# A change to a kernel

A Trainium2 kernel in raw Bass. Each change is traced through the code before it is run; then its result is given, and at the end why.

## The inputs

From the reference program:

~~~python
kernel_name = 'mk_seq_postln_d1_jaxref_r8_d5901f'
_drawn_inputs = setup_inputs
def setup_inputs(seed: int=0):
    np.random.seed(seed)
    _w = jnp.asarray
    def _L0_attn_setup():
        import jax, jax.numpy as jnp
        import numpy as np
        import math
        B, T, C = (2, 256, 256)
        NH, L = (16, 128)
        key = jax.random.key(seed)
        ks = jax.random.split(key, 7)
        s = 0.02
        return {'x': jax.random.normal(ks[0], (B, T, C), dtype=jnp.float32), 'W_lat': jax.random.normal(ks[1], (C, L), dtype=jnp.float32) * s, 'b_lat': jnp.zeros((L,), dtype=jnp.float32), 'W_d': jax.random.normal(ks[2], (C, NH * L), dtype=jnp.float32) * s, 'b_d': jnp.zeros((NH * L,), dtype=jnp.float32), 'W_proj': jax.random.normal(ks[3], (NH * L, C), dtype=jnp.float32) * s, 'b_proj': jnp.zeros((C,), dtype=jnp.float32)}
    _L0_attn_in = _L0_attn_setup()
    def _L0_ffn_setup():
        import jax, jax.numpy as jnp
        import numpy as np
        B, S, D, DFF = (4, 512, 256, 1024)
        CAPACITY_FACTOR = 0.5
        K = int(CAPACITY_FACTOR * S)
        key = jax.random.key(seed)
        ks = jax.random.split(key, 5)
        hidden_states = jax.random.normal(ks[0], (B, S, D), dtype=jnp.float32)
        router_weight = jax.random.normal(ks[1], (D,), dtype=jnp.float32) * 0.02
        router_bias = jnp.zeros((1,), dtype=jnp.float32)
        w1 = jax.random.normal(ks[2], (D, DFF), dtype=jnp.float32) * (1.0 / np.sqrt(D))
        b1 = jnp.zeros((DFF,), dtype=jnp.float32)
        w2 = jax.random.normal(ks[3], (DFF, D), dtype=jnp.float32) * (1.0 / np.sqrt(DFF))
        b2 = jnp.zeros((D,), dtype=jnp.float32)
        return {'hidden_states': hidden_states, 'router_weight': router_weight, 'router_bias': router_bias, 'w1': w1, 'b1': b1, 'w2': w2, 'b2': b2}
    _L0_ffn_in = _L0_ffn_setup()
    _d = {'L0_attn_x': _L0_attn_in['x'], 'L0_attn_W_lat': _L0_attn_in['W_lat'], 'L0_attn_b_lat': _L0_attn_in['b_lat'], 'L0_attn_W_d': _L0_attn_in['W_d'], 'L0_attn_b_d': _L0_attn_in['b_d'], 'L0_attn_W_proj': _L0_attn_in['W_proj'], 'L0_attn_b_proj': _L0_attn_in['b_proj'], 'L0_ffn_router_weight': _L0_ffn_in['router_weight'], 'L0_ffn_router_bias': _L0_ffn_in['router_bias'], 'L0_ffn_w1': _L0_ffn_in['w1'], 'L0_ffn_b1': _L0_ffn_in['b1'], 'L0_ffn_w2': _L0_ffn_in['w2'], 'L0_ffn_b2': _L0_ffn_in['b2']}
    _x0 = _d['L0_attn_x']
    _d['L0_attn_x'] = jax.random.normal(jax.random.fold_in(jax.random.key(seed), 1), (2, 512, 256), dtype=_x0.dtype)
    del _x0
    return _d
def setup_inputs(seed=0):
    import zlib
    import numpy as np
    out = dict(_drawn_inputs(seed))
    spreads = {'L0_attn_b_lat': (0.0, 0.1),
     'L0_attn_b_d': (0.0, 2.0),
     'L0_attn_b_proj': (0.0, 0.1),
     'L0_ffn_b1': (0.0, 0.596),
     'L0_ffn_b2': (0.0, 0.411)}
    factors = {'L0_attn_W_d': 6.639}
    for name, (base, spread) in spreads.items():
        noise = np.random.default_rng([zlib.crc32(name.encode()), seed]).standard_normal(out[name].shape)
        drawn = base * np.exp(spread * noise) if base else spread * noise
        out[name] = jnp.asarray(drawn.astype(out[name].dtype))
    for name, factor in factors.items():
        out[name] = (out[name] * factor).astype(out[name].dtype)
    return out
~~~

## The kernel

This version passes the check below. Parts that the changes do not touch are left out, as marked.

~~~python
import math
from contextlib import ExitStack
import concourse.bass as bass
from concourse import mybir
F32 = mybir.dt.float32
F32R = mybir.dt.float32r
BF16 = mybir.dt.bfloat16
ACT = mybir.ActivationFunctionType
ALU = mybir.AluOpType
AX_X = mybir.AxisListType.X
P = 128
BATCH, SEQ, DIM = 2, 512, 256
HEADS, LAT = 16, 128
FFN = 1024
KEEP = SEQ // 2
TILES = SEQ // P
CH = DIM // P
FCH = FFN // P
RCH = KEEP // P
UNITS = BATCH * HEADS
SCALE = 1.0 / math.sqrt(LAT)
EPS = 1e-5
MASKED = -1.0e38
# ... lines 24 to 31 stand in the diff
        def sb(name, shape, dt=F32, stack=top):
            return stack.enter_context(nc.sbuf_tensor(name, shape, dt))
        def sem(name):
            return top.enter_context(nc.semaphore(name))
        x1 = sb("x1", [P, BATCH * TILES, DIM])
        W2_AT = CH * FFN
        WF_COLS = W2_AT + FCH * DIM
# ... lines 39 to 44 left out
        earlier = sb("earlier", [P, P], BF16)
        iota_row = sb("iota_row", [P, KEEP])
        iota_col = sb("iota_col", [P, RCH])
        B_LAT, B_ONE, BIASES = HEADS, HEADS + 1, HEADS + 1 + FCH
        bias_rows = sb("bias_rows", [BIASES, P])
        bias_cols = sb("bias_cols", [P, BIASES])
# ... lines 51 to 57 left out
        sums = sb("sums", [P, 2, TILES])
        rinv = sb("rinv", [P, 2, TILES])
# ... lines 60 to 76 left out
        selT = sb("selT", [P, BATCH, RCH, SEQ], F32R)
        bank = [top.enter_context(nc.psum_tensor(f"bank{i}", [P, 512], F32)) for i in range(6)]
        ps_s3, ps_s2, ps_s10, ps_t0, ps_t1, ps_qy = bank
        ps_out = top.enter_context(nc.psum_tensor("ps_out", [P, TILES, DIM], F32))
        def sems(name):
            return [sem(f"{name}{b}") for b in range(BATCH)]
        x_in, wd_in, wp_in = sems("x_in"), sems("wd_in"), sems("wp_in")
        wlat_in, bias_in, rows_in, w1_in, w2_in = (sem(n) for n in ("wlat_in", "bias_in", "rows_in", "w1_in", "w2_in"))
        filled, ident_done, consts = sem("filled"), sem("ident_done"), sem("consts")
# ... lines 86 to 101 stand in the diff
            sems(n) for n in ("stats_done", "aggr_done", "var_done", "rstd_done", "ln_done"))
        dots_done, score_done, score_turned, score_row_done = (
            sems(n) for n in ("dots_done", "score_done", "score_turned", "score_row_done"))
# ... lines 105 to 110 left out
        hid_ready, gelu_done, hid_hi_done, hid_split = (
            sems(n) for n in ("hid_ready", "gelu_done", "hid_hi_done", "hid_split"))
        net_ready, net_hi_done, net_split = (
            sems(n) for n in ("net_ready", "net_hi_done", "net_split"))
        scattered, sum_done, stored = sems("scattered"), sems("sum_done"), sems("stored")
        def wait(eng, s, value):
            if not isinstance(value, int) or value > 0:
                eng.wait_ge(s, value)
        att = ExitStack()
        x_nat = sb("x_nat", [P, BATCH * TILES, DIM], F32, att)
        wlat_raw = sb("wlat_raw", [P, CH, LAT], F32, att)
        wlat_hi, wlat_lo = sb("wlat_hi", [P, CH, LAT], F32R, att), sb("wlat_lo", [P, CH, LAT], F32R, att)
        xT_hi = [sb(f"xT_hi{b}", [P, CH, SEQ], F32R, att) for b in range(BATCH)]
        xT_lo = [sb(f"xT_lo{b}", [P, CH, SEQ], F32R, att) for b in range(BATCH)]
# ... lines 125 to 142 stand in the diff
        xs_lo = sb("xs_lo", [P, BATCH, CH, KEEP], F32R)
        hid = sb("hid", [P, FCH, KEEP])
        gelu_first = sb("gelu_first", [P, 1])
        hid_hi = sb("hid_hi", [P, BATCH, FCH, KEEP], F32R)
        hid_lo = sb("hid_lo", [P, BATCH, FCH, KEEP], F32R)
        net_hi = sb("net_hi", [P, BATCH, RCH, DIM], F32R)
# ... lines 149 to 158 stand in the diff
            def live(self, k):
                return 0 <= self.fixed + k < UNITS
            def batch(self, k):
                return (self.fixed + k) // HEADS
            def place(self, k):
                return (self.fixed + k) % 2
            def use(self, k):
                return self.turn + (self.fixed + k) // 2
            def head(self, k):
# ... lines 168 to 170 left out
        def periods(eng, body):
            p = -1
            for first, times in LOOPS + [(LAST, 0)]:
                for q in range(p, first):
                    body(Period(q, q, 0))
                if times:
                    with eng.Fori(0, times) as i:
# ... lines 178 to 184 stand in the diff
        WF_PERIODS = [17, 18, 19, 20, 22, 23, 24, 25]
        WF_PART = WF_COLS // len(WF_PERIODS)
        def x1_of(b):
            return x1[:, b * TILES:(b + 1) * TILES, :]
        def hidden_bank(f):
            return (ps_s10, ps_s2, ps_qy, ps_s10)[f // 2][:, (f % 2) * KEEP:(f % 2 + 1) * KEEP]
        def net_bank(b, r):
            return ps_out[:, 2 * r + b, :]
        def chosen_bank(c):
            return (ps_s3, ps_s2)[c][:, 0:KEEP]
        ps_kT = ps_out[:, 0:2, :].rearrange("p a d -> p (a d)")
        ps_k = ps_out[:, 2:4, :].rearrange("p a d -> p (a d)")
        block = top.enter_context(nc.Block())
        @block.sync
        def _(sp):
            wd = W_d.rearrange("(c p) n -> p c n", p=P)
            def load_wd(unit, place, head, batch):
                wait(sp, wd_split, unit - 1)
                sp.dma_start(wd_raw[place][:], wd[:, :, bass.ds(head * LAT, LAT)]).then_inc(wd_in[place], 16)
            def load_wp(unit, place, head):
                wait(sp, wp_split, unit - 1)
                sp.dma_start(wp_raw[place][:], W_proj[bass.ds(head * LAT, LAT), :]).then_inc(wp_in[place], 16)
# ... lines 207 to 209 left out
            sp.dma_start(bias_rows[0:HEADS, :], b_d.rearrange("(h l) -> h l", l=LAT)).then_inc(bias_in, 16)
            sp.dma_start(bias_rows[B_LAT:B_LAT + 1, :], b_lat.rearrange("(a l) -> a l", a=1)).then_inc(bias_in, 16)
            sp.dma_start(bias_rows[B_ONE:B_ONE + FCH, :], b1.rearrange("(f l) -> f l", l=P)).then_inc(bias_in, 16)
# ... lines 213 to 216 left out
            for dst, src in ((bproj_all, b_proj), (b2_all, b2), (rw_all, router_w), (rb_all, router_b)):
                n = src.shape[0]
                sp.dma_start(dst[:], src.rearrange("(a n) -> a n", a=1).broadcast_to([P, n])).then_inc(rows_in, 16)
# ... lines 220 to 238 left out
        def _(pe):
            def product(dst, left, right, first=True, last=True, check=False):
                (lh, ll), (rh, rl) = left, right
                pe.matmul(dst, lh, rh, start=first, stop=False, skip_group_check=check)
                pe.matmul(dst, lh, rl, start=False, stop=False, skip_group_check=check)
                return pe.matmul(dst, ll, rh, start=False, stop=last, skip_group_check=check)
            def turn_x(b):
# ... lines 246 to 251 stand in the diff
                    last.then_inc(x_turned, 1)
            def project_k(b):
                pe.wait_ge(wlat_split, 1)
                if b:
                    pe.wait_ge(kT_done, b)
                for c in range(CH):
                    pe.wait_ge(x_split, CH * b + c + 1)
                    last = product(ps_kT, (wlat_hi[:, c, :], wlat_lo[:, c, :]),
                                   (xT_hi[b][:, c, :], xT_lo[b][:, c, :]), c == 0, c == CH - 1)
                last.then_inc(kT_ready, 1)
            def turn_k(b):
                pe.wait_ge(kT_done, b + 1)
                if b:
                    pe.wait_ge(k_split, b)
                for j in range(TILES):
                    last = pe.transpose(ps_k[:, j * P:(j + 1) * P], kT[b][:, j * P:(j + 1) * P], ident[:, :])
                last.then_inc(k_turned, 1)
            pe.wait_ge(ident_done, 1)
            turn_x(0)
            pe.wait_ge(bias_in, 48)
            pe.transpose(ps_s2[:, 0:BIASES], bias_rows[:, :], ident[0:BIASES, 0:BIASES]).then_inc(bias_turned, 1)
            project_k(0)
            pe.wait_ge(wd_split, 1)
            for c in range(CH):
                last = product(ps_qy[:, :], (wd_hi[0][:, c, :], wd_lo[0][:, c, :]),
# ... lines 277 to 304 stand in the diff
                wait(pe, pt_lo_done, p * 3 - (3, 4, 2)[n])
                if n == 1 and at.fixed - 1 in (AT_TURN, AT_RANK_ROW, AT_RANK):
                    pe.wait_ge({AT_TURN: score_row_done, AT_RANK_ROW: rank_row_done, AT_RANK: rank_done}[at.fixed - 1][0], 1)
                if at.fixed == 1 and n < CH:
                    pe.wait_ge(x_split, CH + n + 1)
                a = 0
                for i in tiles:
                    for j in range(i, TILES):
                        last = pe.transpose(dst[:, a:a + P], p_tile(s, j)[:, i * P:(i + 1) * P], ident[:, :])
                        a += P
                last.then_inc(pt_ready, 1)
            def queries(at):
                b, s = at.batch(1), at.place(1)
                wait(pe, wd_split, at.p + 2)
                wait(pe, y_lo_done, at.p - 1)
                for c in range(CH):
                    last = product(ps_qy[:, :], (wd_hi[s][:, c, :], wd_lo[s][:, c, :]),
                                   (xT_hi[b][:, c, :], xT_lo[b][:, c, :]), c == 0, c == CH - 1)
                last.then_inc(q_ready, 1)
            def project(at):
                b, s = at.batch(-2), at.place(-2)
                head = at.fixed - 2 - b * HEADS
                wait(pe, wp_split, at.p - 1)
                wait(pe, y_lo_done, at.p - 1)
                if head == 0:
                    if b:
                        pe.wait_ge(out_taken, 2 * b)
                    else:
                        pe.wait_ge(k_split, BATCH)
                        pe.wait_ge(kT_done, BATCH)
                for j in range(TILES):
                    t = slice(j * P, (j + 1) * P)
                    last = product(ps_out[:, j, :], (yT_hi[:, t], yT_lo[:, t]), (wp_hi[s][:, :], wp_lo[s][:, :]),
                                   head == 0 and j % 2 == 0, head == HEADS - 1, True)
                    if j == 1 and at.fixed == LAST - 1:
                        last.then_inc(proj_half, 1)
                last.then_inc(proj_done, 1)
            def values(at):
# ... lines 343 to 357 stand in the diff
                    last = pe.transpose(dst[:, j * P:(j + 1) * P], score[:, b, j:j + 1].to_broadcast([P, P]), ident[:, :])
                last.then_inc(score_turned[b], 1)
            def rank_cols(b, dst):
                pe.wait_ge(compared[b], 3 * TILES - 1)
                for j in range(TILES):
                    for i in range(TILES):
                        pe.matmul(dst[:, j:j + 1], beats[:, i, j * P:(j + 1) * P], ones_bf[:, 0:1],
                                  start=(i == 0), stop=False)
                    last = pe.matmul(dst[:, j:j + 1], ties[:, j, :], ones_bf[:, 0:1], start=False, stop=True)
                last.then_inc(rank_ready[b], 1)
            def rank_rows(b, dst):
                for j in range(TILES):
                    pe.matmul(dst[:, :], ones_bf[:, :], beats[:, j, :], start=(j == 0), stop=False)
                for j in range(TILES):
                    last = pe.matmul(dst[:, j * P:(j + 1) * P], ones_bf[:, :], ties[:, j, :], start=False,
                                     stop=(j == TILES - 1))
                last.then_inc(rank_row_ready[b], 1)
            def gather(b):
                pe.wait_ge(x1_split[b], 2)
                pe.wait_ge(exp_done, 4 * UNITS)
                if b:
                    pe.wait_ge(xs_split[0], CH)
                    pe.wait_ge(gelu_done[0], 4)
                for j in range(TILES):
                    pe.wait_ge(sel_done[b], j + 1)
                    for c in range(CH):
                        t, cs = b * TILES + j, slice(c * P, (c + 1) * P)
                        pe.matmul(chosen_bank(c), x1_hi[:, t, cs], sel[:, t, :], start=(j == 0), stop=False,
                                  skip_group_check=True)
                        last = pe.matmul(chosen_bank(c), x1_lo[:, t, cs], sel[:, t, :], start=False,
                                         stop=(j == TILES - 1), skip_group_check=True)
                        if j == TILES - 1:
                            last.then_inc(gathered[b], 1)
            def hidden(b, fs):
                for f in fs:
                    if f == 0:
                        pe.wait_ge(xs_split[b], CH)
                        pe.wait_ge(wf_split, len(WF_PERIODS))
                        if b:
                            pe.wait_ge(gelu_done[0], FCH)
                    if f == 4 and b == 0:
                        pe.wait_ge(y_lo_done, UNITS)
                    if f == 6:
                        pe.wait_ge(gelu_done[b], 2)
                    for c in range(CH):
# ... lines 403 to 410 stand in the diff
                for r in range(RCH):
# ... lines 412 to 426 stand in the diff
                    pe.wait_ge(rank_done[1], 1)
                    pe.wait_ge(rank_row_done[1], 1)
                else:
                    pe.wait_ge(sum_done[0], TILES)
                for q in range(RCH):
                    pe.wait_ge(net_split[b], q + 1)
                    for j in range(TILES):
                        dst = (ps_t0, ps_t1)[j // 2][:, (j % 2) * DIM:(j % 2 + 1) * DIM]
                        one = selT[:, b, q, j * P:(j + 1) * P]
                        pe.matmul(dst, one, net_hi[:, b, q, :], start=(q == 0 and j % 2 == 0), stop=False,
                                  skip_group_check=True)
                        last = pe.matmul(dst, one, net_lo[:, b, q, :], start=False, stop=(q == RCH - 1),
                                         skip_group_check=True)
# ... lines 440 to 447 stand in the diff
                if at.live(0):
                    scores(at, (3, 2))
                if at.live(1) and at.fixed >= 0:
                    queries(at)
                if at.live(0):
# ... lines 453 to 455 left out
                if at.live(-1):
                    turn(at, 2)
                if at.live(-2):
                    if at.fixed == LAST - 1:
                        hidden(0, range(0, 2))
                    project(at)
# ... lines 462 to 469 stand in the diff
                if at.fixed == AT_TURN:
                    turn_scores(0, ps_t1)
                if at.fixed == AT_RANK:
                    rank_cols(0, ps_t1)
# ... lines 474 to 486 stand in the diff
            hidden(1, range(FCH))
            for r in range(RCH):
                net_out(1, r)
            scatter(1)
        @block.scalar
        def _(act):
# ... lines 493 to 499 stand in the diff
                    act.wait_ge(x_turned, CH * b + c + 1)
                    act.copy(xT_hi[b][:, c, :], (ps_t0, ps_t1)[c][:, :]).then_inc(x_hi_done, 1)
            def kT_high(b):
                act.wait_ge(kT_done, b + 1)
# ... lines 504 to 515 stand in the diff
                    wait(act, negmax_done, at.p * 4 + (4 - j if j > 1 else 4))
                    act.activation(p_tile(s, j), score_bank[j], ACT.Exp, bias=negmax[:, s, j:j + 1],
# ... lines 518 to 525 stand in the diff
                    wait(act, y_ready, p - 1)
                    wait(act, proj_done, p - 2)
                    act.copy(yT_hi[:, :], ps_qy[:, :]).then_inc(y_hi_done, 1)
                if at.fixed - 1 == AT_TURN:
                    row_of_scores(0, ps_t1)
                if at.fixed - 1 == AT_RANK:
# ... lines 532 to 539 stand in the diff
                    turned(at, 1)
                if at.live(0):
                    wait(act, pt_ready, p * 3 - 3)
# ... lines 543 to 558 stand in the diff
                if at.fixed == UNITS - 1:
                    act.wait_ge(consts, CONSTS)
# ... lines 561 to 563 left out
            def x1_high(b):
                for half in range(2):
                    t = slice(b * TILES + 2 * half, b * TILES + 2 * half + 2)
                    act.wait_ge(ln_done[b], 2 * half + 2)
                    act.copy(x1_hi[:, t, :], x1[:, t, :]).then_inc(x1_hi_done[b], 1)
            def row_of_scores(b, src):
                act.wait_ge(score_turned[b], 1)
                if b:
                    act.wait_ge(compared[0], 3 * TILES - 1)
                act.copy(score_row[:, :], src[:, :]).then_inc(score_row_done[b], 1)
                act.activation(half_tanh[:, b, :], score[:, b, :], ACT.Tanh, bias=0.0, scale=0.5).then_inc(tanh_done[b], 1)
            def row_of_ranks(b, src):
# ... lines 576 to 578 left out
                act.copy(rank_row[:, :], src[:, :]).then_inc(rank_row_done[b], 1)
            def col_of_ranks(b, src):
                act.wait_ge(rank_ready[b], 1)
                if b:
# ... lines 583 to 596 stand in the diff
                    act.copy(xs_hi[:, b, c, :], chosen_bank(c)).then_inc(xs_hi_done[b], 1)
            def net_high(b, r):
# ... lines 599 to 628 stand in the diff
                                  ALU.add).then_inc(kT_done, 1)
            def kT_low(b):
                dve.wait_ge(kT_hi_done, b + 1)
# ... lines 632 to 642 stand in the diff
            kT_bias(0)
# ... lines 644 to 649 stand in the diff
                                  bproj_all[:, :].unsqueeze(1).broadcast_to([P, TILES, DIM]),
                                  ALU.add).then_inc(x1_started, 1)
            def maxima(at, js):
                s = at.place(0)
                for j in js:
                    if j:
                        wait(dve, scores_ready, at.p * 3 + {3: 1, 2: 2, 1: 3}[j])
                    dve.tensor_reduce(negmax[:, s, j:j + 1], score_bank[j], AX_X, ALU.max,
# ... lines 658 to 666 stand in the diff
                    wait(dve, y_hi_done, p - 1)
                    dve.tensor_tensor(yT_lo[:, :], ps_qy[:, :], yT_hi[:, :].bitcast(F32),
                                      ALU.subtract).then_inc(y_lo_done, 1)
                if at.live(0):
                    maxima(at, (3, 2))
# ... lines 672 to 698 stand in the diff
                if at.fixed == HEADS + 1:
                    for half in range(2):
# ... lines 701 to 722 left out
            def take_out(b, half):
                dve.wait_ge(*((proj_half, 1) if b and half == 0 else (proj_done, (b + 1) * HEADS)))
                dve.wait_ge(x1_started, b + 1)
                t = slice(b * TILES + 2 * half, b * TILES + 2 * half + 2)
                dve.tensor_tensor(x1[:, t, :], ps_out[:, 2 * half:2 * half + 2, :], x1[:, t, :],
                                  ALU.add).then_inc(out_taken, 1)
            def layernorm_stats(b, which, half):
                k = which * BATCH + b
                tiles = range(2 * half, 2 * half + 2)
# ... lines 732 to 838 left out
        def _(pool):
            def split(hi, lo, src, hi_done, split_done, number):
                pool.tensor_tensor(hi, src, zero[:, 0:src.free_size()].rearrange("p (a c) -> p a c", a=src.shape[1]) if len(src.shape) == 3 else
                                   zero[:, 0:src.free_size()], ALU.add).then_inc(hi_done, 1)
                wait(pool, hi_done, number + 1)
                pool.tensor_tensor(lo, src, hi.bitcast(F32), ALU.subtract).then_inc(split_done, 1)
            def split_wd(unit, place, use):
                wait(pool, wd_in[place], (use + 1) * 16)
                wait(pool, q_ready, unit - 1)
# ... lines 848 to 858 left out
            pool.wait_ge(filled, 4)
            pool.affine_select(out=mask_bf[:, :], in_=mask_bf[:, :], compare_op=ALU.is_ge, fill=MASKED, base=0,
# ... lines 861 to 868 stand in the diff
                if at.live(2):
                    split_wd(at.p + 2, at.place(2), at.use(2))
                if at.live(-1):
                    s = at.place(-1)
                    wait(pool, wp_in[s], (at.use(-1) + 1) * 16)
                    wait(pool, proj_done, at.p - 2)
                    split(wp_hi[s][:], wp_lo[s][:], wp_raw[s][:], wp_hi_done, wp_split, at.p - 1)
                if at.fixed == 1:
                    pool.memset(ones_bf[:, :], 1.0).then_inc(consts, 1)
                    pool.iota(iota_row[:, :], pattern=[[1, KEEP]], base=0, channel_multiplier=0,
                              allow_small_or_imprecise_dtypes=True).then_inc(consts, 1)
                    pool.iota(iota_col[:, :], pattern=[[P, RCH]], base=0, channel_multiplier=1,
                              allow_small_or_imprecise_dtypes=True).then_inc(consts, 1)
                    pool.memset(minus_half[:, :], -0.5).then_inc(consts, 1)
                    pool.memset(ones_row[:, :], 1.0).then_inc(consts, 1)
# ... lines 884 to 945 left out
~~~

## The check

Each version is built for the chip and then run in the instruction-level simulator with its race detector on. The run must end, and the outputs must be finite and agree with the reference within bounds. A version can fail by a data race, a semaphore race, a deadlock, NaN or inf, wrong values, a read of memory that it has not written, or a refusal by the build. The simulator fills memory that was never written with NaN and refuses most reads of bytes that still belong to an earlier tile.

## Change 1, to the kernel above

~~~diff
--- before.py
+++ after.py
@@ -24,8 +24,8 @@
 MIN_N = 256
 P_OFF = [P * (j * (j + 1) // 2) for j in range(TILES)]
 P_COLS = P * TILES * (TILES + 1) // 2
-PT_OFF = {3: P, 2: 2 * P, 1: 4 * P, 0: 7 * P}
-PT_COLS = 11 * P
+PT_OFF = {2: 0, 1: 2 * P, 0: 5 * P}
+PT_COLS = 9 * P
 def mk_layer_kernel(nc, x, W_lat, b_lat, W_d, b_d, W_proj, b_proj, router_w, router_b,
                     w1, b1, w2, b2, out):
     with ExitStack() as top:
@@ -86,16 +86,20 @@
         bias_turned, bias_done = sem("bias_turned"), sem("bias_done")
         wlat_hi_done, wlat_split = sem("wlat_hi_done"), sem("wlat_split")
         x_turned, x_hi_done, x_split, x1_started = sem("x_turned"), sem("x_hi_done"), sem("x_split"), sem("x1_started")
-        kT_ready, kT_done, kT_hi_done, kT_split = sem("kT_ready"), sem("kT_done"), sem("kT_hi_done"), sem("kT_split")
-        k_turned, k_hi_done, k_split = sem("k_turned"), sem("k_hi_done"), sem("k_split")
+        kT_ready, kT_done, kT_hi_done, kT_first_done, kT_split = (
+            sem(n) for n in ("kT_ready", "kT_done", "kT_hi_done", "kT_first_done", "kT_split"))
+        k_turned, k_last_done, k_hi_done, k_split = (
+            sem(n) for n in ("k_turned", "k_last_done", "k_hi_done", "k_split"))
         wd_hi_done, wd_split = sem("wd_hi_done"), sem("wd_split")
         wp_hi_done, wp_split = sem("wp_hi_done"), sem("wp_split")
         wf_hi_done, wf_split = sem("wf_hi_done"), sem("wf_split")
-        q_ready, q_hi_done, q_lo_done = sem("q_ready"), sem("q_hi_done"), sem("q_lo_done")
+        q_ready, q_first_done, q_hi_done, q_lo_done = (
+            sem(n) for n in ("q_ready", "q_first_done", "q_hi_done", "q_lo_done"))
         scores_ready, negmax_done, exp_done, rinv_done = (
             sem(n) for n in ("scores_ready", "negmax_done", "exp_done", "rinv_done"))
         norm_act, norm_dve = sem("norm_act"), sem("norm_dve")
-        pt_ready, pt_hi_done, pt_lo_done = sem("pt_ready"), sem("pt_hi_done"), sem("pt_lo_done")
+        pt_ready, pt_last_done, pt_hi_done, pt_lo_done = (
+            sem(n) for n in ("pt_ready", "pt_last_done", "pt_hi_done", "pt_lo_done"))
         y_ready, y_hi_done, y_lo_done = sem("y_ready"), sem("y_hi_done"), sem("y_lo_done")
         proj_done, proj_half, out_taken = sem("proj_done"), sem("proj_half"), sem("out_taken")
         stats_done, aggr_done, var_done, rstd_done, ln_done = (
@@ -125,18 +129,22 @@
         kT = [sb(f"kT{b}", [P, SEQ], F32, att) for b in range(BATCH)]
         kT_hi = [sb(f"kT_hi{b}", [P, SEQ], F32R, att) for b in range(BATCH)]
         kT_lo = [sb(f"kT_lo{b}", [P, SEQ], F32R, att) for b in range(BATCH)]
-        k_hi = [sb(f"k_hi{b}", [P, TILES, LAT], F32R, att) for b in range(BATCH)]
-        k_lo = [sb(f"k_lo{b}", [P, TILES, LAT], F32R, att) for b in range(BATCH)]
+        kT_first = [sb(f"kT_first{b}", [P, P], F32, att) for b in range(BATCH)]
+        k_hi = [sb(f"k_hi{b}", [P, TILES - 1, LAT], F32R, att) for b in range(BATCH)]
+        k_lo = [sb(f"k_lo{b}", [P, TILES - 1, LAT], F32R, att) for b in range(BATCH)]
+        k_last = [sb(f"k_last{b}", [P, LAT], F32, att) for b in range(BATCH)]
         wd_raw = [sb(f"wd_raw{s}", [P, CH, LAT], F32, att) for s in range(2)]
         wd_hi = [sb(f"wd_hi{s}", [P, CH, LAT], F32R, att) for s in range(2)]
         wd_lo = [sb(f"wd_lo{s}", [P, CH, LAT], F32R, att) for s in range(2)]
         wp_raw = [sb(f"wp_raw{s}", [P, DIM], F32, att) for s in range(2)]
         wp_hi = [sb(f"wp_hi{s}", [P, DIM], F32R, att) for s in range(2)]
         wp_lo = [sb(f"wp_lo{s}", [P, DIM], F32R, att) for s in range(2)]
+        qT_first = [sb(f"qT_first{s}", [P, P], F32, att) for s in range(2)]
         qT_hi = [sb(f"qT_hi{s}", [P, SEQ], F32R, att) for s in range(2)]
         qT_lo = [sb(f"qT_lo{s}", [P, SEQ], F32R, att) for s in range(2)]
         yT_hi, yT_lo = sb("yT_hi", [P, SEQ], F32R, att), sb("yT_lo", [P, SEQ], F32R, att)
         probs = [sb(f"probs{s}", [P, P_COLS], F32, att) for s in range(2)]
+        pT_last = sb("pT_last", [P, P], F32, att)
         pT_hi, pT_lo = sb("pT_hi", [P, PT_COLS], F32R, att), sb("pT_lo", [P, PT_COLS], F32R, att)
         att.close()
         xs_hi = sb("xs_hi", [P, BATCH, CH, KEEP], F32R)
@@ -149,10 +157,10 @@
         net_lo = sb("net_lo", [P, BATCH, RCH, DIM], F32R)
         def p_tile(s, j):
             return probs[s][:, P_OFF[j]:P_OFF[j] + (j + 1) * P]
-        score_bank = {3: ps_s3[:, :], 2: ps_s2[:, 0:384], 1: ps_s10[:, MIN_N:2 * MIN_N], 0: ps_s10[:, 0:P]}
-        turns = [([0], ps_t0, slice(PT_OFF[0], PT_OFF[0] + 4 * P)),
-                 ([1], ps_t1, slice(PT_OFF[1], PT_OFF[1] + 3 * P)),
-                 ([3, 2], ps_t0, slice(PT_OFF[3], PT_OFF[3] + 3 * P))]
+        score_bank = {3: ps_s3[:, :], 2: ps_s2[:, 0:3 * P], 1: ps_s10[:, 2 * P:4 * P], 0: ps_s10[:, 0:P]}
+        turns = [([0], ps_t0, ps_t0[:, :], slice(PT_OFF[0], PT_OFF[0] + 4 * P)),
+                 ([1], ps_t1, ps_t1[:, 0:3 * P], slice(PT_OFF[1], PT_OFF[1] + 3 * P)),
+                 ([3, 2], ps_t0, ps_t0[:, P:3 * P], slice(PT_OFF[2], PT_OFF[2] + 2 * P))]
         class Period:
             def __init__(self, p, fixed, turn):
                 self.p, self.fixed, self.turn = p, fixed, turn
@@ -178,7 +186,7 @@
                         for q in range(first, first + 2):
                             body(Period(i * 2 + q, q, i))
                 p = first + 2 * times
-        CONSTS = 10
+        CONSTS = 8
         (AT_STATS, AT_APPLY, AT_SCORE, AT_TURN, AT_COMPARE, AT_COMPARE_2, AT_RANK, AT_RANK_ROW,
          AT_SELECT_T) = range(HEADS + 2, HEADS + 11)
         AT_SELECT = AT_RANK_ROW
@@ -246,6 +254,8 @@
                 pe.wait_ge(x_in[b], 32 if b == 0 else 16)
                 for c in range(CH):
                     dst = (ps_t0, ps_t1)[c]
+                    if b:
+                        pe.wait_ge(x_split, c + 1)
                     for j in range(TILES):
                         last = pe.transpose(dst[:, j * P:(j + 1) * P],
                                             x_nat[:, b * TILES + j, c * P:(c + 1) * P], ident[:, :])
@@ -277,28 +287,33 @@
                                (xT_hi[0][:, c, :], xT_lo[0][:, c, :]), c == 0, c == CH - 1)
             last.then_inc(q_ready, 1)
             turn_k(0)
-            pe.wait_ge(consts, 4)
-            pe.wait_ge(kT_split, 1)
+            turn_x(1)
+            pe.wait_ge(consts, 2)
             pe.wait_ge(bias_done, 1)
             def scores(at, js):
                 p, b, s = at.p, at.batch(0), at.place(0)
-                if at.fixed == HEADS and js[0] == TILES - 1:
-                    pe.wait_ge(kT_split, 2)
+                if at.fixed == b * HEADS:
+                    pe.wait_ge(kT_split, b + 1)
+                    pe.wait_ge(kT_first_done, b + 1)
                 for j in js:
-                    n = max((j + 1) * P, MIN_N)
-                    dst = {3: ps_s3[:, :], 2: ps_s2[:, 0:384], 1: ps_s10[:, MIN_N:], 0: ps_s10[:, 0:MIN_N]}[j]
+                    n = (j + 1) * P
+                    dst = score_bank[j]
                     if j == 3:
                         wait(pe, q_lo_done, p + 1)
+                        wait(pe, q_first_done, p + 1)
                     if j:
                         wait(pe, exp_done, p * 4 - {3: 3, 2: 2, 1: 0}[j])
                     t = slice(j * P, (j + 1) * P)
-                    product(dst, (qT_hi[s][:, t], qT_lo[s][:, t]), (kT_hi[b][:, 0:n], kT_lo[b][:, 0:n]), last=False)
+                    if j:
+                        product(dst, (qT_hi[s][:, t], qT_lo[s][:, t]), (kT_hi[b][:, 0:n], kT_lo[b][:, 0:n]), last=False)
+                    else:
+                        pe.matmul(dst, qT_first[s][:, :], kT_first[b][:, :], start=True, stop=False)
                     last = pe.matmul(dst[:, t], ident_bf[:, :], mask_bf[:, :], start=False, stop=True)
                     if j != 1:
                         last.then_inc(scores_ready, 1)
             def turn(at, n):
                 p, s = at.p, at.place(-1)
-                tiles, dst, _ = turns[n]
+                tiles, dst, _, _ = turns[n]
                 if n == 0:
                     wait(pe, norm_act, p)
                     wait(pe, norm_dve, p * 3)
@@ -343,15 +358,16 @@
                 p, b = at.p, at.batch(-1)
                 if at.fixed - 1 == b * HEADS:
                     pe.wait_ge(k_split, b + 1)
+                    pe.wait_ge(k_last_done, b + 1)
                 wait(pe, q_lo_done, p + 2 if at.live(1) else UNITS)
-                for i, ready in ((0, 1), (1, 2), (2, 3), (3, 3)):
-                    if i < 3:
-                        wait(pe, pt_lo_done, p * 3 - 3 + ready)
-                    n = max((TILES - i) * P, MIN_N)
-                    a = PT_OFF[i] + (TILES - i) * P - n
-                    last = product(ps_qy[:, SEQ - n:], (k_hi[b][:, i, :], k_lo[b][:, i, :]),
-                                   (pT_hi[:, a:a + n], pT_lo[:, a:a + n]), i == 0, i == TILES - 1)
-                last.then_inc(y_ready, 1)
+                for i in range(TILES - 1):
+                    wait(pe, pt_lo_done, p * 3 - 2 + i)
+                    n = (TILES - i) * P
+                    t = slice(PT_OFF[i], PT_OFF[i] + n)
+                    product(ps_qy[:, SEQ - n:], (k_hi[b][:, i, :], k_lo[b][:, i, :]),
+                            (pT_hi[:, t], pT_lo[:, t]), i == 0, False)
+                wait(pe, pt_last_done, p)
+                pe.matmul(ps_qy[:, SEQ - P:], k_last[b][:, :], pT_last[:, :], start=False, stop=True).then_inc(y_ready, 1)
             def turn_scores(b, dst):
                 pe.wait_ge(score_done[b], 1)
                 for j in range(TILES):
@@ -403,8 +419,7 @@
                         w = slice(c * FFN + f * P, c * FFN + (f + 1) * P)
                         last = product(hidden_bank(f), (wf_hi[:, w], wf_lo[:, w]),
                                        (xs_hi[:, b, c, :], xs_lo[:, b, c, :]), c == 0, c == CH - 1)
-                    if f % 2:
-                        last.then_inc(hid_ready[b], 1)
+                    last.then_inc(hid_ready[b], 1)
             def start_net():
                 pe.wait_ge(out_taken, 2 * BATCH)
                 pe.wait_ge(consts, CONSTS)
@@ -412,15 +427,16 @@
                     for b in range(BATCH):
                         pe.matmul(net_bank(b, r), ones_row[:, :], b2_all[0:1, :], start=(b == 0), stop=False,
                                   skip_group_check=True)
-            def net_out(b, r):
-                for f in range(FCH):
+            def net_out(b, r, fs=range(FCH)):
+                for f in fs:
                     if r == 0:
                         pe.wait_ge(hid_split[b], f + 1)
                     w = slice(W2_AT + f * DIM, W2_AT + (f + 1) * DIM)
                     t = slice(r * P, (r + 1) * P)
                     last = product(net_bank(b, r), (hid_hi[:, b, f, t], hid_lo[:, b, f, t]),
                                    (wf_hi[:, w], wf_lo[:, w]), False, f == FCH - 1, True)
-                last.then_inc(net_ready[b], 1)
+                    if f == FCH - 1:
+                        last.then_inc(net_ready[b], 1)
             def scatter(b):
                 pe.wait_ge(selT_done[b], RCH)
                 if b == 0:
@@ -440,8 +456,6 @@
                         if j % 2 and q == RCH - 1:
                             last.then_inc(scattered[b], 1)
             def period(at):
-                if at.fixed == 1:
-                    project_k(1)
                 if at.live(-1):
                     turn(at, 0)
                     turn(at, 1)
@@ -462,8 +476,7 @@
                 if at.live(-1):
                     values(at)
                 if at.fixed == 0:
-                    turn_x(1)
-                if at.fixed == 1:
+                    project_k(1)
                     turn_k(1)
                 if at.fixed in (AT_TURN, AT_RANK_ROW, AT_RANK):
                     pe.wait_ge(pt_lo_done, at.p * 3 - 1)
@@ -474,13 +487,16 @@
                 if at.fixed == AT_RANK_ROW:
                     rank_rows(0, ps_t1)
             periods(pe, period)
-            hidden(0, range(2, FCH))
+            hidden(0, range(2, 6))
             start_net()
-            net_out(0, 0)
+            hidden(0, range(6, FCH))
+            net_out(0, 0, range(0, 2))
             turn_scores(1, ps_t0)
-            net_out(0, 1)
+            net_out(0, 0, range(2, FCH))
+            net_out(0, 1, range(0, 6))
             pe.wait_ge(score_row_done[1], 1)
             rank_cols(1, ps_t0)
+            net_out(0, 1, range(6, FCH))
             rank_rows(1, ps_t1)
             gather(1)
             scatter(0)
@@ -493,7 +509,10 @@
             def split_queries(k, place, head):
                 wait(act, q_ready, k + 1)
                 wait(act, scores_ready, k * 3 - 3)
-                act.activation(qT_hi[place][:, :], ps_qy[:, :], ACT.Identity, bias=bias_cols[:, bass.ds(head, 1)],
+                bias = bias_cols[:, bass.ds(head, 1)]
+                act.activation(qT_first[place][:, :], ps_qy[:, 0:P], ACT.Identity, bias=bias,
+                               scale=1.0).then_inc(q_first_done, 1)
+                act.activation(qT_hi[place][:, P:], ps_qy[:, P:], ACT.Identity, bias=bias,
                                scale=1.0).then_inc(q_hi_done, 1)
             def x_high(b):
                 for c in range(CH):
@@ -504,12 +523,14 @@
                 act.mul(kT_hi[b][:, :], kT[b][:, :], SCALE).then_inc(kT_hi_done, 1)
             def k_high(b):
                 act.wait_ge(k_turned, b + 1)
-                act.copy(k_hi[b][:, :, :], ps_k.rearrange("p (j l) -> p j l", l=LAT)).then_inc(k_hi_done, 1)
+                act.copy(k_last[b][:, :], ps_k[:, SEQ - P:]).then_inc(k_last_done, 1)
+                act.copy(k_hi[b][:, :, :], ps_k[:, 0:SEQ - P].rearrange("p (j l) -> p j l", l=LAT)).then_inc(k_hi_done, 1)
             x_high(0)
             kT_high(0)
             act.wait_ge(bias_done, 1)
             split_queries(0, 0, 0)
             k_high(0)
+            x_high(1)
             def exps(at, js):
                 s = at.place(0)
                 for j in js:
@@ -518,8 +539,9 @@
                                    scale=1.0, accum_out=sums[:, s, j:j + 1]).then_inc(exp_done, 1)
             def turned(at, n):
                 wait(act, pt_ready, at.p * 3 - 2 + n)
-                dst = turns[n][2]
-                act.copy(pT_hi[:, dst], turns[n][1][:, 0:dst.stop - dst.start]).then_inc(pt_hi_done, 1)
+                if n == 2:
+                    act.copy(pT_last[:, :], ps_t0[:, 0:P]).then_inc(pt_last_done, 1)
+                act.copy(pT_hi[:, turns[n][3]], turns[n][2]).then_inc(pt_hi_done, 1)
             def period(at):
                 p = at.p
                 if at.live(-2):
@@ -532,8 +554,6 @@
                     col_of_ranks(0, ps_t1)
                 if at.fixed - 1 == AT_RANK_ROW:
                     row_of_ranks(0, ps_t1)
-                if at.fixed == 1:
-                    kT_high(1)
                 if at.live(-1):
                     wait(act, y_ready, p - 1)
                     turned(at, 0)
@@ -543,16 +563,16 @@
                     exps(at, (3, 2))
                 if at.live(1) and at.fixed >= 0:
                     split_queries(p + 1, at.place(1), at.head(1))
+                if at.live(0):
+                    wait(act, rinv_done, p * 2 + 1)
+                    act.mul(p_tile(at.place(0), 3), p_tile(at.place(0), 3),
+                            rinv[:, at.place(0), 3:4]).then_inc(norm_act, 1)
                 if at.live(-1):
                     turned(at, 2)
                 if at.live(0):
                     exps(at, (1, 0))
-                    wait(act, rinv_done, p + 1)
-                    act.mul(p_tile(at.place(0), 3), p_tile(at.place(0), 3),
-                            rinv[:, at.place(0), 3:4]).then_inc(norm_act, 1)
                 if at.fixed == 0:
-                    x_high(1)
-                if at.fixed == 1:
+                    kT_high(1)
                     k_high(1)
                 if at.fixed == AT_SCORE:
                     x1_high(0)
@@ -583,14 +603,20 @@
                     act.wait_ge(sel_done[0], TILES)
                 act.copy(rank[:, :], src[:, 0:TILES]).then_inc(rank_done[b], 1)
             def gelu(b, f):
-                if f % 2 == 0:
-                    act.wait_ge(hid_ready[b], f // 2 + 1)
+                act.wait_ge(hid_ready[b], f + 1)
                 if b:
                     act.wait_ge(hid_split[0], f + 1)
                 act.activation(hid[:, f, :], hidden_bank(f), ACT.Gelu_apprx_tanh,
                                bias=bias_cols[:, B_ONE + f:B_ONE + f + 1], scale=1.0).then_inc(gelu_done[b], 1)
+            def hidden_high(b, f):
                 act.wait_ge(gelu_done[b], f + 1)
                 act.copy(hid_hi[:, b, f, :], hid[:, f, :]).then_inc(hid_hi_done[b], 1)
+            def hidden_layer(b):
+                gelu(b, 0)
+                for f in range(1, FCH):
+                    gelu(b, f)
+                    hidden_high(b, f - 1)
+                hidden_high(b, FCH - 1)
             def chosen(b):
                 for c in range(CH):
                     act.wait_ge(gathered[b], c + 1)
@@ -599,30 +625,27 @@
                 act.wait_ge(net_ready[b], r + 1)
                 act.copy(net_hi[:, b, r, :], net_bank(b, r)).then_inc(net_hi_done[b], 1)
             periods(act, period)
-            for f in range(FCH):
-                gelu(0, f)
+            hidden_layer(0)
+            row_of_scores(1, ps_t0)
             x1_high(1)
-            row_of_scores(1, ps_t0)
             net_high(0, 0)
             col_of_ranks(1, ps_t0)
             row_of_ranks(1, ps_t1)
             net_high(0, 1)
             chosen(1)
-            for f in range(FCH):
-                gelu(1, f)
+            hidden_layer(1)
             for r in range(RCH):
                 net_high(1, r)
         @block.vector
         def _(dve):
             def queries_low(k, place, head):
                 wait(dve, q_hi_done, k + 1)
-                dve.scalar_tensor_tensor(qT_lo[place][:, :], ps_qy[:, :], bias_cols[:, bass.ds(head, 1)],
-                                         qT_hi[place][:, :].bitcast(F32), ALU.add, ALU.subtract).then_inc(q_lo_done, 1)
-            def x_low(b):
-                for c in range(CH):
-                    dve.wait_ge(x_hi_done, CH * b + c + 1)
-                    dve.tensor_tensor(xT_lo[b][:, c, :], (ps_t0, ps_t1)[c][:, :],
-                                      xT_hi[b][:, c, :].bitcast(F32), ALU.subtract).then_inc(x_split, 1)
+                dve.scalar_tensor_tensor(qT_lo[place][:, P:], ps_qy[:, P:], bias_cols[:, bass.ds(head, 1)],
+                                         qT_hi[place][:, P:].bitcast(F32), ALU.add, ALU.subtract).then_inc(q_lo_done, 1)
+            def x_low(b, c):
+                dve.wait_ge(x_hi_done, CH * b + c + 1)
+                dve.tensor_tensor(xT_lo[b][:, c, :], (ps_t0, ps_t1)[c][:, :],
+                                  xT_hi[b][:, c, :].bitcast(F32), ALU.subtract).then_inc(x_split, 1)
             def kT_bias(b):
                 dve.wait_ge(kT_ready, b + 1)
                 dve.tensor_scalar(kT[b][:, :], ps_kT, bias_cols[:, B_LAT:B_LAT + 1], None,
@@ -632,11 +655,13 @@
                 dve.wait_ge(kT_done, b + 1)
                 dve.scalar_tensor_tensor(kT_lo[b][:, :], kT[b][:, :], SCALE, kT_hi[b][:, :].bitcast(F32),
                                          ALU.mult, ALU.subtract).then_inc(kT_split, 1)
+                dve.tensor_scalar(kT_first[b][:, :], kT[b][:, 0:P], SCALE, None, ALU.mult).then_inc(kT_first_done, 1)
             def k_low(b):
                 dve.wait_ge(k_hi_done, b + 1)
-                dve.tensor_tensor(k_lo[b][:, :, :], ps_k.rearrange("p (j l) -> p j l", l=LAT),
+                dve.tensor_tensor(k_lo[b][:, :, :], ps_k[:, 0:SEQ - P].rearrange("p (j l) -> p j l", l=LAT),
                                   k_hi[b][:, :, :].bitcast(F32), ALU.subtract).then_inc(k_split, 1)
-            x_low(0)
+            for c in range(CH):
+                x_low(0, c)
             dve.wait_ge(bias_turned, 1)
             dve.tensor_copy(bias_cols[:, :], ps_s2[:, 0:BIASES]).then_inc(bias_done, 1)
             dve.wait_ge(bias_done, 1)
@@ -644,6 +669,7 @@
             kT_low(0)
             queries_low(0, 0, 0)
             k_low(0)
+            x_low(1, 0)
             def start_x1(b):
                 dve.wait_ge(rows_in, 64)
                 dve.tensor_tensor(x1_of(b), x_nat[:, b * TILES:(b + 1) * TILES, :],
@@ -658,9 +684,18 @@
                                       negate=True).then_inc(negmax_done, 1)
             def turned(at, n):
                 wait(dve, pt_hi_done, at.p * 3 - 2 + n)
-                dst = turns[n][2]
-                dve.tensor_tensor(pT_lo[:, dst], turns[n][1][:, 0:dst.stop - dst.start],
-                                  pT_hi[:, dst].bitcast(F32), ALU.subtract).then_inc(pt_lo_done, 1)
+                _, _, src, dst = turns[n]
+                dve.tensor_tensor(pT_lo[:, dst], src, pT_hi[:, dst].bitcast(F32), ALU.subtract).then_inc(pt_lo_done, 1)
+            def inverse_sums(at, js, exps):
+                s = at.place(0)
+                wait(dve, exp_done, at.p * 4 + exps)
+                dve.reciprocal(rinv[:, s, js], sums[:, s, js]).then_inc(rinv_done, 1)
+            def normalise(at, js):
+                s = at.place(0)
+                wait(dve, rinv_done, at.p * 2 + (1 if js[0] > 1 else 2))
+                for j in js:
+                    dve.tensor_scalar(p_tile(s, j), p_tile(s, j), rinv[:, s, j:j + 1], None,
+                                      ALU.mult).then_inc(norm_dve, 1)
             def period(at):
                 p = at.p
                 if at.live(-2):
@@ -672,27 +707,25 @@
                 if at.live(-1):
                     turned(at, 0)
                     turned(at, 1)
+                if at.fixed == 0:
+                    x_low(1, 1)
+                if at.live(0):
+                    inverse_sums(at, slice(2, 4), 2)
+                    normalise(at, (2,))
                 if at.live(1) and at.fixed >= 0:
                     queries_low(p + 1, at.place(1), at.head(1))
-                if at.fixed == 1:
-                    kT_low(1)
                 if at.live(0):
                     maxima(at, (1, 0))
+                if at.fixed == 0:
+                    kT_bias(1)
                 if at.live(-1):
                     turned(at, 2)
                 if at.live(0):
-                    s = at.place(0)
-                    wait(dve, exp_done, p * 4 + 4)
-                    dve.reciprocal(rinv[:, s, :], sums[:, s, :]).then_inc(rinv_done, 1)
-                    wait(dve, rinv_done, p + 1)
-                    for j in (2, 1, 0):
-                        dve.tensor_scalar(p_tile(s, j), p_tile(s, j), rinv[:, s, j:j + 1], None,
-                                          ALU.mult).then_inc(norm_dve, 1)
+                    inverse_sums(at, slice(0, 2), 4)
+                    normalise(at, (1, 0))
                 if at.fixed == 0:
-                    x_low(1)
+                    kT_low(1)
                     start_x1(0)
-                    kT_bias(1)
-                if at.fixed == 1:
                     k_low(1)
                 if at.fixed == 2:
                     start_x1(1)
@@ -861,8 +894,6 @@
                                pattern=[[-1, P]], channel_multiplier=1).then_inc(consts, 1)
             pool.wait_ge(ident_done, 1)
             pool.tensor_copy(ident_bf[:, :], ident[:, :]).then_inc(consts, 1)
-            pool.memset(pT_hi[:, 0:P].bitcast(F32), 0.0).then_inc(consts, 1)
-            pool.memset(pT_lo[:, 0:P].bitcast(F32), 0.0).then_inc(consts, 1)
             pool.affine_select(out=earlier[:, :], in_=earlier[:, :], compare_op=ALU.is_gt, fill=0.0,
                                base=0, pattern=[[1, P]], channel_multiplier=-1).then_inc(consts, 1)
             def period(at):
~~~

### Trace

1. The diff, in order.
- Constants: `PT_OFF` becomes {2: 0, 1: 2P, 0: 5P}; `PT_COLS` goes from 11P to 9P.
- Semaphores: adds `kT_first_done`, `k_last_done`, `q_first_done`, `pt_last_done`.
- Buffers: adds fp32 `kT_first`, `k_last`, `qT_first`, `pT_last`; `k_hi`/`k_lo` shrink to three tiles.
- `score_bank`, `turns`: score tile 0 is 128 wide; the third turn is split into 0:P and P:3P.
- `CONSTS` 10 to 8; the PE wait on `consts` 4 to 2; two Pool memsets removed.
- `turn_x(1)`, `project_k(1)`, `turn_k(1)` and their ACT and DVE partners move earlier.
- `scores`, `values`: plain fp32 products for the last 128-wide piece.
- `hid_ready` is raised for every f; `gelu` waits for f + 1; `hidden_high` is separated from it.
- `net_out` takes a range of f; the PE and ACT tails are reordered.
- `rinv_done` rises twice a period; normalising is split.

2. Space and overlays. Added: 1024 + 1024 + 1024 + 512 = 3584 bytes per partition. Removed: 4 × 512 from `k_hi`/`k_lo` and 2 × 1024 from `pT_hi`/`pT_lo`, 4096 in all. Attention storage shrinks by 512 bytes. Up to `wd_raw` the changes cancel (+1024 − 2048 + 1024), so the buffers from `wd_raw` to `wp_lo` keep their places under `att.close()`. Among the printed overlays, the new tenants under `hid_lo` are `kT_first` and `k_last`, last read by PE in units 31's scores and values. `hid_lo` follows `hid_ready`, raised by later PE matmuls. This closes, as PE matmuls complete in program order.

3. Turned probabilities. In `turn(at, 2)`, tile 3 puts one block at 0:P and tile 2 puts two at P:3P. ACT reads 0:P into `pT_last`, then P:3P into `pT_hi[0:2P]`. Turn 1 fills 2P:5P and turn 0 fills 5P:9P; every column is owned once. In `values`, n is 512, 384, 256, then 128 by `k_last`, with waits `p*3-2`, `p*3-1`, `p*3`, matching three increments each period. For p = 1 these are 1, 2, 3; for p = 32 they are 94, 95, 96. `pt_last_done` is 1 and 32 there. Overwriting `pT_last` comes after ACT's `y_ready, p - 1`. No read of the removed zero columns remains.

4. Queries and keys. Could an unwritten part of `qT_hi` be read? Columns 0:P are no longer written, but only j = 0 would read them and it uses `qT_first[s]`. PE waits `q_first_done, p + 1` at j = 3, before j = 0. Reuse is held by `scores_ready, k * 3 - 3`, which covers unit k − 2. `kT_first` is awaited at fixed 0 and 16; `k_last` at 1 and 17. All new matmul pairs are fp32 with fp32, outputs in one bank. The j = 0 start in `ps_s10` clears bits only after the j = 1 group is complete, so its data remain.

5. Early second batch. `turn_x(1)` rewrites `ps_t0` after `x_split` 1 and `ps_t1` after 2. DVE does `x_low(1, 0)` in the prologue and `x_low(1, 1)` in period 0 after its first maxima; PE meanwhile needs only batch 0 for `scores` and `queries`. `project_k(1)` then sees `x_split` 3 and 4, DVE runs `kT_bias(1)`, PE `turn_k(1)`, ACT `kT_high(1)` and `k_high(1)`, DVE `kT_low(1)` and `k_low(1)`. No cycle appears. In period 1, `turn` still waits `CH + n + 1` on `x_split`.

6. Normalising. `exps(at, (3, 2))` brings `exp_done` to 4p + 2, which `inverse_sums(at, slice(2, 4), 2)` awaits. That makes `rinv_done` 2p + 1, awaited by ACT's `mul` and DVE's tile 2. The second gives 2p + 2. At p = 0 these are 1 and 2, at p = 31 they are 63 and 64. `norm_dve` still counts three per unit. DVE's `maxima(at, (1, 0))` precedes its `turned(at, 2)`, and ACT's `mul`, `turned(at, 2)`, `exps(at, (1, 0))` can proceed.

7. Constants. Pool's first two increments are mask and `ident_bf`, exactly what PE needs at 2. Removing two of ten gives `CONSTS` 8.

8. Tail. ACT now does `row_of_scores(1, ps_t0)` before `x1_high(1)`. A cycle would need `score_done[1]` to depend on `x1_hi_done[1]`; those DVE or Pool lines are left out, so nothing is concluded. PE's `start_net` before f = 6 waits `out_taken` 4, whose DVE place in the tail is left out too. `net_out` splits keep every f once: 0:2 and 2:8, then 0:6 and 6:8, with `net_ready` at f = 7.

9. Hidden banks. `hidden_bank(f)` gives f = 0 and 1 the left and right halves of `ps_s10`, 2 and 3 those of `ps_s2`, 4 and 5 those of `ps_qy`, 6 and 7 `ps_s10` again. Each half is 256 fp32, so a pair is one 2 KiB bank over all 128 partitions. Formerly `if f % 2:` raised `hid_ready` after both halves, and ACT waited `f // 2 + 1`. Now `last.then_inc(hid_ready[b], 1)` follows each f and `gelu` has `act.wait_ge(hid_ready[b], f + 1)`. Does another wait hold PE off the other half?

10. Batch 1 by hand. At f = 0 PE waits `xs_split[1]` 2, `wf_split` 8 and `gelu_done[0]` 8, then issues six matmuls into `ps_s10[:, 0:256]`; `hid_ready[1]` becomes 1. At f = 1 no wait applies (the tests are f == 0, f == 4 with b == 0, f == 6), so six matmuls write `ps_s10[:, 256:512]` at once. ACT has finished `chosen(1)`, which PE needed, and stands at `gelu(1, 0)`. Its other wait, `hid_split[0]` 1, is already met because `net_out(0, 0)` awaited it. ACT therefore reads `ps_s10[:, 0:256]` with nothing ordering it against PE's f = 1 writes to that bank and those quadrants.

11. The bytes are disjoint, but the Trainium skill's PSUM page says that a TensorE write and a ScalarE read of one bank and quadrant collide even at disjoint columns, with an error and wrong read data, and that guards belong to the bank. The same opening exists at f = 2/3, 4/5 and 6/7 in both batches. In batch 0, f = 6 waits only for `gelu_done` 2; f = 7 follows with no wait while `gelu(0, 6)` may read.

12. The changed attention code keeps whole-bank handoffs: scores 1 and 0 share one increment, and `pT_last`, `k_last`, `qT_first` are read by ACT before DVE is released. Those close. The unpaired `hid_ready` does not, and in batch 1 the matmuls of f = 1 follow directly on the release of ACT, so overlap is expected. The forecast is a PSUM bank conflict between PE and ACT in the hidden layer; the remaining doubt is whether the check reports conflicts at disjoint columns, with the unseen tail order of step 8 second.

Verdict before the run: it fails with a data race (chance of passing: 38 in 100).

### Result

The version failed with a data race.

~~~text
PsumBankConflict: PSUM bank conflict (core 0): Activation READ(bank2) and the earlier PE WRITE(bank2) both use PSUM bank 2, partitions 0-31, and nothing orders them: the earlier instruction is PE instruction #1749 and engine Activation is only synchronized with PE instructions through #1743.
Prior Instruction I-2090 :  PE Matmult out=[dt.float32@bank2_set+256:[[512, 128], [1, 256]]] in=[dt.float32r@xs_hi_set+256:[[1024, 128], [1, 256]], dt.float32r@wf_lo_set+1152:[[4096, 128], [1, 128]]] start_tensor_calc=False stop_tensor_calc=True tile_size=(128, 128) tile_position=(0, 0)  update:S[hid_ready0]++1
Current Instruction I-3141 : ACT Activation wait:S[hid_ready0]>=1 out=[dt.float32@hid_set:[[2048, 128], [1, 256]]] in=[dt.float32@bank2_set:[[512, 128], [1, 256]], dt.float32@bias_cols_set+17:[[25, 128], [1, 1]], 1, 0] func=ActivationFunctionType.Gelu_apprx_tanh  update:S[gelu_done0]++1
~~~

## Trying a fix

Steps 9 to 12 found it; here in batch 0. PE #1749 is f = 1's last matmul, in `bank2` from column 256; `hid_ready0` at 1 covers only #1743, f = 0. ACT's `gelu(0, 0)` reads columns 0:256. The repair must signal each completed bank pair.

~~~diff
--- before.py
+++ after.py
@@ -420,5 +420,6 @@
                         last = product(hidden_bank(f), (wf_hi[:, w], wf_lo[:, w]),
                                        (xs_hi[:, b, c, :], xs_lo[:, b, c, :]), c == 0, c == CH - 1)
-                    last.then_inc(hid_ready[b], 1)
+                    if f % 2:
+                        last.then_inc(hid_ready[b], 1)
             def start_net():
                 pe.wait_ge(out_taken, 2 * BATCH)
@@ -604,5 +605,6 @@
                 act.copy(rank[:, :], src[:, 0:TILES]).then_inc(rank_done[b], 1)
             def gelu(b, f):
-                act.wait_ge(hid_ready[b], f + 1)
+                if f % 2 == 0:
+                    act.wait_ge(hid_ready[b], f // 2 + 1)
                 if b:
                     act.wait_ge(hid_split[0], f + 1)
~~~

Four increments now match ACT waits 1 to 4, each after both halves of a bank. PE's `gelu_done` 2 before f = 6 still covers both reads of `ps_s10`. The PE ranges 0:2, 2:6 and 6:8 keep pairs whole, so no wait crosses `start_net` within a pair. The separated `hidden_high` stays. The remaining risk is the left-out DVE order around `out_taken` and the moved `x1_high(1)`. Chance of passing: 84 in 100.

The patched version passed the check.

The run confirms that one increment per bank pair removes the conflict and that the moved `x1_high(1)` and the left-out `out_taken` order pass the check; it was not run on a chip. The patch cures the fault. It gives up the per-f `hid_ready`, hence the overlap of `gelu` on an even f with the next f's matmuls. "must signal each completed bank pair" is too strong: a PE wait on `gelu_done` before each odd f would also order them.

## Why change 1 failed

The rule is that of the Trainium skill's PSUM page: a TensorE write and a ScalarE read are kept apart by bank and quadrant, not by column. Before the change, `if f % 2:` raised `hid_ready` only after both halves of a bank, and `gelu` waited `f // 2 + 1`; that protected these lines. A chip would be harmed where the accesses overlap, by a collision error and wrong read data.

The trace in hindsight. The forecast was right. Steps 9 to 11 decided it.

Step 12 is false in "`pT_last`, `k_last`, `qT_first` are read by ACT": ACT writes them, from `ps_t0`, `ps_k` and `ps_qy`, and PE reads them. Its point about ACT preceding DVE still stands, since those writes come before the increments that release DVE.

Step 10 works the conflict out for batch 1; the message meets it first in batch 0, at f = 0 and 1, which `hidden(0, range(0, 2))` issues.

The doubt of step 12 about disjoint columns is settled: the check objects. Step 8 rested on left-out lines; the patched version keeps that tail order and passes. Step 4's order of scores 1 and 0 rests on a left-out call.

To carry over. When a change signals a PSUM consumer per tile instead of per pair of tiles, check whether the tiles share a bank and a quadrant: unless another wait orders it, the next matmul into the other half then runs unordered against the reader, and disjoint columns do not help.
